# A change to a kernel

A Trainium2 kernel in raw Bass. Each change is traced through the code before it is run; then its result is given, and at the end why.

## The inputs

The reference program's inputs, by name, type and shape:

~~~text
L0_attn_a_x: float32 [4, 256, 512]
L0_attn_a_Wqkv: float32 [512, 384]
L0_attn_a_bqkv: float32 [384]
L0_attn_a_Wo: float32 [128, 512]
L0_attn_a_bo: float32 [512]
L0_attn_b_wq: float32 [512, 512]
L0_attn_b_wk: float32 [512, 512]
L0_attn_b_wv: float32 [512, 512]
L0_attn_b_wo: float32 [512, 512]
L0_ffn_qweight: int32 [512, 256]
L0_ffn_scale: float32 [512, 1]
L0_ffn_zero: float32 [512, 1]
L0_ffn_bias: float32 [512]
~~~

## The kernel

This version passes the check below. Parts that the changes do not touch are left out, as marked.

~~~python
from contextlib import ExitStack
import numpy as np
import concourse.bass as bass
from concourse import mybir
F32 = mybir.dt.float32
F32R = mybir.dt.float32r
BF16 = mybir.dt.bfloat16
I32 = mybir.dt.int32
ALU = mybir.AluOpType
ACT = mybir.ActivationFunctionType
AX = mybir.AxisListType.X
P = 128
B, S, C = 4, 256, 512
NT = S // P
KT = C // P
DA = C // 4
H, HD = 32, 16
THETA = 10000.0
EPS = 1e-5
UH = P // HD
NU = B * KT
GH = 4
NG = UH // GH
Q_PARTS = (0, 0, 0, 1, 1, 2)
K_PARTS = (0, 1, 2, 0, 1, 0)
KROWS = HD * len(Q_PARTS)
SROWS = KROWS + 2
QK_SLOTS = 4
V_SLOTS = 3
XN_SLOTS = 4
MROWS = P - SROWS
BANKS = 8
BANK = 512
DMA_SCRATCH = 512
def rope_tables():
    inv = 1.0 / THETA ** (np.arange(0, HD, 2)[:HD // 2].astype(np.float32) / HD)
    f = np.outer(np.arange(S), inv).astype(np.float32)
    pair = (np.arange(P) % HD) // 2
    sign = np.where(np.arange(P) % 2 == 0, -1.0, 1.0).astype(np.float32)
    cos = np.cos(f).T[pair]
    sin = np.sin(f).T[pair] * sign[:, None]
    return np.ascontiguousarray(np.stack([cos, sin], 1).astype(np.float32))
def mask_rows():
# ... lines 44 to 54 left out
    half = np.tile(rows.view(np.uint32) >> 16, (1, 1, NT)).astype(np.uint16)
    return np.ascontiguousarray(half).view(np.int32)
PLAN = [
# ... lines 58 to 172 left out
    ("MK", 14, 0), ("MX", 15, 1, 1), ("OS", 1, 0), ("VP", 7, 0), ("MT", 15), ("M1", 15), ("M2", 15), ("SM", 15),
    ("ST", 14, 1), ("VP", 7, 1), ("EX", 14, 1), ("MK", 14, 1), ("VV", 7), ("T", 4, 2, 1), ("TH", 4, 2, 1),
    ("T", 4, 2, 0), ("TH", 4, 2, 0), ("TL", 4, 2, 0), ("BA", 4, 2, 1), ("PV", 14, 0), ("FS", 4, 2, 0), ("NX", 13),
    ("ST", 15, 0), ("OS", 1, 1), ("PV", 14, 1), ("EX", 15, 0), ("ST", 15, 1), ("EX", 15, 1), ("NA", 14), ("NB", 13),
    ("NX", 14), ("NB", 14), ("F", 4, 2, 0), ("FD", 4, 2, 0), ("MK", 15, 0), ("OS", 0, 0), ("MK", 15, 1), ("PV", 15, 0),
    ("PV", 15, 1), ("TL", 4, 2, 1), ("F", 4, 2, 1), ("NA", 15), ("NX", 15), ("NB", 15), ("DH", 3, 0), ("DL", 3, 0),
    ("KP", 4, 0), ("WO", 3, 0), ("DH", 3, 1), ("FS", 4, 2, 1), ("DL", 3, 1), ("WO", 3, 1), ("OD", 3, 0),
    ("LN", 4, 3, 0), ("RS", 4, 3, 0), ("NO", 4, 3, 0), ("OD", 3, 1), ("LN", 4, 3, 1), ("RS", 4, 3, 1), ("BA", 4, 3, 0),
    ("KP", 5, 1), ("T", 4, 3, 0), ("TH", 4, 3, 0), ("TL", 4, 3, 0), ("NO", 4, 3, 1), ("KP", 7, 2), ("T", 4, 3, 1),
# ... lines 182 to 184 left out
READ_BY = {"WT": "WC", "T": "TL", "QK": "QC", "QV": "VC", "SA": "AE", "VA": "AC", "ET": "EC", "OA": "OC", "WA": "WD",
           "F": "FD", "PJ": "RO", "VP": "VV", "MT": "M2", "PV": "NA", "WO": "OD"}
PAIRS = ("PJ", "VP", "PV")
def bank_turns():
    bank_of, before, owner, pool, turn = {}, {}, [None] * BANKS, range(BANKS), 1
    last_s = max(i for i, st in enumerate(PLAN) if st[0] == "S")
    for i, st in enumerate(PLAN):
        k = st[0]
        if k == "S" and k not in before:
            before[k], pool = [o for o in owner[:3] if o], range(3, BANKS)
        if k == "ST" and k not in before:
            before[k], pool = [o for o in owner[3:6] if o], range(6, BANKS)
        if i == last_s:
            pool, owner[:3] = [*pool, 0, 1, 2], [("MX", *st[1:3], t) for t in (0, 1, 1)]
        if k == "KP":
            bank_of[st], before[st] = 5, owner[5] if len(pool) == BANKS else ("EX", NU - 1, NG - 1)
            continue
        if k not in READ_BY or (k in PAIRS and st[2]):
            continue
        bank = pool[turn % len(pool)]
        turn += 1
        bank_of[st], before[st] = bank, owner[bank]
        owner[bank] = (READ_BY[k], *(st[1:2] if k in PAIRS else st[1:]))
    return bank_of, before
def xt_turns():
    slot_of, before, readers, pieces = {}, {}, {}, {}
    for st in PLAN:
        if st[0] not in ("T", "DH"):
            continue
        s, b, t = st[1:] if st[0] == "T" else (5, *st[1:])
        slot = (b % 2, b % 2, 2, 0, 1)[s - 1]
        slot_of[st], before[st] = slot, readers.get((slot, t), [])
        readers[slot, t] = {1: [("QK", b), ("QV", b)], 2: [("F", 2, b, t)], 4: [("F", 4, b, t)], 5: [("WO", b, t)],
                            3: [("PJ", 4 * b + m, 1) for m in range(KT)] + [("VP", 2 * b + i, 1) for i in range(2)]}[s]
    return slot_of, before
def hybrid_block_kernel(nc, x, Wqkv, bqkv, Wo, bo, wq, wk, wv, wo, qweight, scale, zero, bias, rope, mask, out):
    nth, count = {}, {}
    for st in PLAN:
        nth[st] = count.get(st[0], 0)
        count[st[0]] = nth[st] + 1
    bank_of, bank_before = bank_turns()
    xt_of, xt_before = xt_turns()
    norms = [st for st in PLAN if st[0] == "NO"]
    split = {st[1:3] for st in PLAN if st[0] == "RS" and len(st) == 4}
    with ExitStack() as ctx:
        def sb(name, shape, dt, where=ctx):
            return where.enter_context(nc.sbuf_tensor(name, shape, dt))
        def sem(name):
            return ctx.enter_context(nc.semaphore(name))
        psum = ctx.enter_context(nc.psum_tensor("psum", [P, BANKS * BANK], F32))
        def bank(k, n=1):
            return psum[:, k * BANK:(k + n) * BANK]
# ... lines 237 to 248 left out
        QK = sb("QK", [P, QK_SLOTS, 2, UH, S], BF16)
        V = sb("V", [P, V_SLOTS, NT, 2 * UH, 2 * HD], F32)
        X = sb("X", [P, B, NT, C], F32)
# ... lines 252 to 260 left out
        XN = sb("XN", [P, XN_SLOTS, C], F32)
        O = sb("O", [P, KT, S], F32)
# ... lines 263 to 274 left out
        mv_sign = sb("mv_sign", [P, NT, 2], F32)
        mv_eps = sb("mv_eps", [P, NT, 2], F32)
        minus_half = sb("minus_half", [P, NT], F32)
        bqkv_c = sb("bqkv_c", [P, 4], F32)
# ... lines 279 to 281 left out
        EA = sb("EA", [P, NT, S], F32)
# ... lines 283 to 287 left out
        E = sb("E", [P, 2, GH * 3 * P], F32)
        TR = sb("TR", [P, NG * S], F32)
        TN = sb("TN", [P, S], F32)
        inv_o = sb("inv_o", [P, NG, S // 32], F32)
        parts = sb("parts", [P, 2, 3, 2 * S], BF16)
        SH = sb("SH", [P, 2, 2 * S], F32)
        CC = sb("CC", [P, 2, 2 * S], F32)
        nmax = sb("nmax", [P, 2, UH, NT], F32)
        mrow = sb("mrow", [UH * NT, 2, 2, P], BF16)
        scratch = nc.dram_tensor("qk_parts", (2, 3, 2, P, S), BF16, kind="Internal").ap()
        done = {k: sem(f"done_{k}") for k in count if k not in ("D", "KP", "QM", "SS", "SL", "SM", "OS")}
        loaded = {st[1:]: sem("loaded_" + "_".join(map(str, st[1:]))) for st in PLAN if st[0] == "D"}
        consts_ready, consts_cleared, v_ones, ln_consts = (sem(n) for n in ("consts", "cleared", "v_ones", "ln_consts"))
        parts_stored = [sem(f"parts_stored{i}") for i in range(2)]
        qk_loaded = [sem(f"qk_loaded{i}") for i in range(QK_SLOTS)]
        m_loaded = [sem(f"m_loaded{i}") for i in range(2)]
        out_done = sem("out_done")
        dve_link, pool_link = sem("dve_link"), sem("pool_link")
        def upto(*st):
            return nth[st] + 1
        def last_of(*sts):
            return max(nth[st] + 1 for st in sts)
        def stack_loads(u):
            return 16 * (2 + (2 * len(Q_PARTS) + 1) * (u // QK_SLOTS) + 2 * len(Q_PARTS))
        def queries(u):
            return QK[:, u % QK_SLOTS, 0]
        def keys(u):
            return QK[:, u % QK_SLOTS, 1]
        def values(v):
            return V[:, V_SLOTS - 1 - v % V_SLOTS]
        def xt_half(xt, st):
            t = st[-1]
            return xt[:, xt_of[st], :, t * P:(t + 1) * P]
        part_of = (slice(0, 2 * DA), slice(2 * DA, 3 * DA))
        def blocks(ps):
            return ps.rearrange("p (k n) -> p k n", n=P)
        def rows(w):
            return w.rearrange("(k p) n -> p k n", p=P)
# ... lines 326 to 329 left out
        def _(sp):
            for st in PLAN:
                k = st[0]
                if k == "D":
# ... lines 334 to 348 left out
                    elif what == "bias_f":
                        sp.dma_start(bias_f[:], bias.partition_broadcast(P)).then_inc(here, 16)
                    elif what == "wo1":
                        sp.dma_start(wo1[:], Wo).then_inc(here, 16)
# ... lines 353 to 356 left out
                elif k == "SS":
                    u = st[1]
                    sp.wait_ge(done["P3"], upto("P3", u))
                    if u >= 2:
                        sp.wait_ge(qk_loaded[(u - 2) % QK_SLOTS], stack_loads(u - 2))
                    sp.dma_start(scratch[u % 2].rearrange("c a d t -> d (c a) t"),
                                 parts[:, u % 2].rearrange("p c (a t) -> p (c a) t", a=2)
                                 ).then_inc(parts_stored[u % 2], 16)
                elif k == "QM":
                    slot = st[1]
                    if slot == QK_SLOTS - 1:
                        sp.wait_ge(done["QK"], B)
                        sp.wait_ge(done["QV"], B)
# ... lines 370 to 372 left out
                    for a in range(2):
                        sp.dma_start(QK[KROWS:P, slot, a].bitcast(I32),
                                     mask[:, a:a + 1, :].to_broadcast((P - KROWS, UH, S // 2))
                                     ).then_inc(qk_loaded[slot], 16)
                elif k == "SL":
                    u = st[1]
                    sp.wait_ge(parts_stored[u % 2], 16 * (u // 2 + 1))
                    if u >= QK_SLOTS:
                        sp.wait_ge(done["ST"], upto("ST", u - QK_SLOTS, NG - 1))
                        sp.dma_start(queries(u)[KROWS:SROWS].bitcast(I32),
                                     mask[0:2, 0:1, :].to_broadcast((2, UH, S // 2))
                                     ).then_inc(qk_loaded[u % QK_SLOTS], 16)
                    elif u == QK_SLOTS - 1:
                        sp.wait_ge(done["QK"], B)
                        sp.wait_ge(done["QV"], B)
# ... lines 388 to 390 left out
                    for a, (stack, which) in enumerate(((queries(u), Q_PARTS), (keys(u), K_PARTS))):
                        for row, c in enumerate(which):
                            sp.dma_start(stack[row * HD:(row + 1) * HD],
                                         scratch[u % 2, c, a].rearrange("(h d) t -> d h t", d=HD)
                                         ).then_inc(qk_loaded[u % QK_SLOTS], 16)
                elif k == "SM":
                    u = st[1]
                    sp.wait_ge(done["M1"], upto("M1", u))
                    sp.wait_ge(done["M2"], upto("M2", u))
                    for r in range(2):
                        sp.dma_start(queries(u)[KROWS + r:KROWS + r + 1].rearrange("p h (t q) -> p (h t) q", t=NT),
                                     mrow[:, u % 2, r]).then_inc(m_loaded[u % 2], 16)
                elif k == "OS":
                    b, t = st[1:]
# ... lines 405 to 408 left out
        def _(pool):
            links = [0]
            def link(ins):
                links[0] += 1
                ins.then_inc(pool_link, 1)
                pool.wait_ge(pool_link, links[0])
# ... lines 415 to 417 left out
            nc.gpsimd.memset(mv_sign[:, :, 1], 1.0).then_inc(ln_consts, 1)
            nc.gpsimd.memset(mv_eps[:, :, 0], 0.0).then_inc(ln_consts, 1)
            nc.gpsimd.memset(mv_eps[:, :, 1], EPS).then_inc(ln_consts, 1)
            nc.gpsimd.memset(minus_half[:], -0.5).then_inc(ln_consts, 1)
            pool.wait_ge(consts_cleared, 2)
            for m in (ident, ident_h):
                nc.gpsimd.affine_select(out=m[:], in_=m[:], compare_op=ALU.not_equal, fill=1.0, base=0,
                                        pattern=[[-1, P]], channel_multiplier=1).then_inc(consts_ready, 1)
            for v in range(V_SLOTS - 1):
                nc.gpsimd.memset(values(v)[:, :, :, HD:], 1.0).then_inc(v_ones, 1)
            pool.wait_ge(ln_consts, 5)
            pool.wait_ge(v_ones, V_SLOTS - 1)
            for st in PLAN:
                k = st[0]
                if k == "RS":
                    s, b = st[1:3]
                    ts = slice(st[3], st[3] + 1) if len(st) == 4 else slice(0, NT)
                    sl = (s - 1) * B + b
                    pool.wait_ge(done["LN"], last_of(*[("LN", s, b, t) for t in range(NT)[ts]]))
                    link(nc.gpsimd.tensor_tensor(mv[:, sl, ts], mv[:, sl, ts], mv_sign[:, ts], ALU.mult))
                    link(nc.gpsimd.tensor_tensor(mv[:, sl, ts], mv[:, sl, ts], mv_eps[:, ts], ALU.add))
                    link(nc.gpsimd.tensor_tensor(rstd[:, sl, ts], mv[:, sl, ts, 1], minus_half[:, ts], ALU.pow))
                    nc.gpsimd.tensor_tensor(offset[:, sl, ts], mv[:, sl, ts, 0], rstd[:, sl, ts], ALU.mult
                                            ).then_inc(done[k], 1)
                elif k == "BA":
                    s, b, t = st[1:]
                    pool.wait_ge(loaded["bias_o" if s == 1 else "bias_f",], 16)
                    pool.wait_ge(done["NO"], upto("NO", s, b, t))
                    nc.gpsimd.tensor_tensor(X[:, b, t], X[:, b, t], (bias_o if s == 1 else bias_f)[:], ALU.add
                                            ).then_inc(done[k], 1)
                elif k == "VL":
                    pool.wait_ge(done["VH"], 1)
                    nc.gpsimd.tensor_tensor(wqkv_lo[:, :, part_of[1]], wqkv_raw[:, :, part_of[1]],
                                            wqkv_hi[:, :, part_of[1]].bitcast(F32), ALU.subtract).then_inc(done[k], 1)
                elif k == "WL":
                    m, part = st[1], slice(2 * st[2], 2 * st[2] + 2)
                    pool.wait_ge(done["WH"], upto("WH", *st[1:]))
# ... lines 455 to 460 left out
                elif k == "RP":
                    u = st[1]
                    pool.wait_ge(loaded["table",], 16)
                    pool.wait_ge(done["RO"], upto("RO", u))
                    sh = SH[:, u % 2].rearrange("p (a t) -> p a t", a=2)
                    link(nc.gpsimd.tensor_tensor(sh, sh, table[:, 1:2, :].to_broadcast((P, 2, S)), ALU.mult))
                    nc.gpsimd.tensor_tensor(SH[:, u % 2], SH[:, u % 2], CC[:, u % 2], ALU.add).then_inc(done[k], 1)
                elif k == "R1":
                    u = st[1]
                    pool.wait_ge(done["P1"], upto("P1", u))
                    nc.gpsimd.tensor_tensor(SH[:, u % 2], SH[:, u % 2], parts[:, u % 2, 0], ALU.subtract
                                            ).then_inc(done[k], 1)
                elif k == "MK":
# ... lines 474 to 481 left out
        def _(act):
            def copy(out_, in_):
                return nc.scalar.activation(out_, in_, ACT.Copy)
            for st in PLAN:
# ... lines 486 to 494 left out
                elif k == "WC":
                    act.wait_ge(done["WT"], upto("WT", st[1]))
                    copy(wf[:, st[1]], bank(bank_of["WT", st[1]]).bitcast(BF16)[:, 0:C]).then_inc(done[k], 1)
                elif k == "NO":
                    s, b, t = st[1:]
                    n, sl = nth[st], (s - 1) * B + b
                    act.wait_ge(done["RS"], last_of(("RS", s, b, t) if (s, b) in split else ("RS", s, b)))
                    if n >= XN_SLOTS:
                        act.wait_ge(done["T"], upto("T", *norms[n - XN_SLOTS][1:]))
                    more = {"accum_out": row_sum[:, s // 2 - 1, b, t:t + 1]} if s in (2, 4) else {}
                    nc.scalar.activation(XN[:, n % XN_SLOTS], X[:, b, t], ACT.Identity, bias=offset[:, sl, t:t + 1],
                                         scale=rstd[:, sl, t:t + 1], **more).then_inc(done[k], 1)
                elif k == "TH":
                    tr = ("T", *st[1:])
                    act.wait_ge(done["T"], upto(*tr))
                    for reader in xt_before[tr]:
                        act.wait_ge(done[reader[0]], upto(*reader))
                    copy(xt_half(XT_hi, tr), blocks(bank(bank_of[tr]))).then_inc(done[k], 1)
                elif k == "DH":
                    b, t = st[1:]
                    act.wait_ge(done["NB"], last_of(*[("NB", KT * b + m) for m in range(KT)]))
                    for reader in xt_before[st]:
                        act.wait_ge(done[reader[0]], upto(*reader))
                    copy(xt_half(XT_hi, st), O[:, :, t * P:(t + 1) * P]).then_inc(done[k], 1)
                elif k == "QC":
                    b = st[1]
                    act.wait_ge(loaded["bqkv",], 16)
                    act.wait_ge(done["QS"], 1)
                    act.wait_ge(done["QK"], upto("QK", b))
                    if b >= 2:
                        act.wait_ge(done["SA"], upto("SA", b - 2))
                    ps = bank(bank_of["QK", b])
                    for i in range(2):
                        last = nc.scalar.activation(qkT[:, b % 2, i], ps[:, i * S:(i + 1) * S], ACT.Identity,
                                                    bias=bqkv_c[:, (3, 1)[i]:(4, 2)[i]],
                                                    scale=1.0 if i else float(DA) ** -0.5)
                    last.then_inc(done[k], 1)
                elif k == "VC":
                    b = st[1]
                    act.wait_ge(loaded["bqkv",], 16)
                    act.wait_ge(done["QV"], upto("QV", b))
                    if b:
                        act.wait_ge(done["VA"], upto("VA", b - 1))
                    nc.scalar.activation(vT[:], bank(bank_of["QV", b])[:, 0:S], ACT.Identity, bias=bqkv_c[:, 2:3]
                                         ).then_inc(done[k], 1)
                elif k == "AC":
                    b = st[1]
                    act.wait_ge(done["VA"], upto("VA", b))
                    if b:
                        act.wait_ge(done["OA"], upto("OA", b - 1))
                    copy(va[:].rearrange("p t d -> p (t d)"), bank(bank_of["VA", b])[:, 0:NT * DA]).then_inc(done[k], 1)
                elif k == "AE":
                    b = st[1]
                    act.wait_ge(done["AM"], upto("AM", b))
                    if b:
                        act.wait_ge(done["ET"], upto("ET", b - 1))
                    if b >= 2:
                        act.wait_ge(done["AI"], upto("AI", b - 2))
                    ps = bank(bank_of["SA", b])
                    for t in range(NT):
                        last = nc.scalar.activation(EA[:, t], ps[:, t * S:(t + 1) * S], ACT.Exp,
                                                    bias=nmax_a[:, b % 2, t:t + 1],
                                                    accum_out=sum_a[:, b % 2, t:t + 1])
                    last.then_inc(done[k], 1)
                elif k == "EC":
                    b = st[1]
                    act.wait_ge(done["ET"], upto("ET", b))
                    if b:
                        act.wait_ge(done["OA"], upto("OA", b - 1))
                    copy(ETs[:].rearrange("p k q -> p (k q)"), bank(bank_of["ET", b])).then_inc(done[k], 1)
                elif k == "OC":
                    b = st[1]
                    act.wait_ge(done["OA"], upto("OA", b))
                    if b:
                        act.wait_ge(done["WA"], upto("WA", b - 1, NT - 1))
                    copy(OTa[:], bank(bank_of["OA", b])[:, 0:S]).then_inc(done[k], 1)
                elif k == "P1":
                    u = st[1]
                    act.wait_ge(done["RP"], upto("RP", u))
                    if u >= 2:
                        act.wait_ge(parts_stored[u % 2], 16 * (u // 2))
                    copy(parts[:, u % 2, 0], SH[:, u % 2]).then_inc(done[k], 1)
                elif k == "P2":
                    u = st[1]
                    act.wait_ge(done["R1"], upto("R1", u))
                    copy(parts[:, u % 2, 1], SH[:, u % 2]).then_inc(done[k], 1)
                elif k == "VV":
                    v = st[1]
                    act.wait_ge(done["VP"], upto("VP", v, NT - 1))
# ... lines 584 to 588 left out
                    copy(values(v)[:, :, :, 0:HD],
                         bank(bank_of["VP", v, 0]).rearrange("p (t h d) -> p t h d", t=NT, d=HD)).then_inc(done[k], 1)
                elif k == "M1":
                    u = st[1]
                    act.wait_ge(done["MT"], upto("MT", u))
                    if u >= 2:
                        act.wait_ge(m_loaded[u % 2], 32 * (u // 2))
                    copy(mrow[:, u % 2, 0], bank(bank_of["MT", u])[0:UH * NT, 0:P]).then_inc(done[k], 1)
                elif k == "EX":
                    n = nth[st]
# ... lines 599 to 601 left out
                    nc.scalar.activation(E[:, n % 2], bank(3, 3), ACT.Exp, scale=float(HD) ** -0.5
                                         ).then_inc(done[k], 1)
        @block.vector
        def _(dve):
            links = [0]
            def link(ins):
                links[0] += 1
                ins.then_inc(dve_link, 1)
                dve.wait_ge(dve_link, links[0])
            for st in PLAN:
                k = st[0]
                if k == "DQ":
                    dve.wait_ge(loaded["q",], 16)
                    w = w_int[:].rearrange("p k (i e) -> p k i e", e=2)
                    nc.vector.tensor_scalar(w[:, :, :, 0], q_int[:], 4, 15, ALU.logical_shift_right, ALU.bitwise_and)
                    link(nc.vector.tensor_scalar(w[:, :, :, 1], q_int[:], 15, None, ALU.bitwise_and))
                    nc.vector.tensor_copy(w_f[:], w_int[:]).then_inc(done[k], 1)
                elif k == "QL":
                    dve.wait_ge(done["QH"], 1)
                    nc.vector.tensor_tensor(wqkv_lo[:, :, part_of[0]], wqkv_raw[:, :, part_of[0]],
                                            wqkv_hi[:, :, part_of[0]].bitcast(F32), ALU.subtract).then_inc(done[k], 1)
                elif k == "QS":
                    dve.wait_ge(loaded["bqkv",], 16)
                    nc.vector.tensor_scalar(bqkv_c[:, 3:4], bqkv_c[:, 0:1], float(DA) ** -0.5, None, ALU.mult
                                            ).then_inc(done[k], 1)
                elif k == "DS":
                    dve.wait_ge(loaded["zs",], 32)
                    nc.vector.scalar_tensor_tensor(shift_r[:], zero_r[:], -1.0, scale_r[:], ALU.mult, ALU.mult
                                                   ).then_inc(done[k], 1)
                elif k == "LN":
# ... lines 632 to 635 left out
                    else:
                        made_x = {2: ("WD", b, t), 3: ("FD", 2, b, t), 4: ("OD", b, t)}[s]
                        dve.wait_ge(done[made_x[0]], upto(*made_x))
                    link(nc.vector.bn_stats(stats[:, n % 2], X[:, b, t]))
                    nc.vector.bn_aggr(mv[:, sl, t], stats[:, n % 2]).then_inc(done[k], 1)
                elif k == "TL":
                    tr = ("T", *st[1:])
                    dve.wait_ge(done["TH"], upto("TH", *st[1:]))
                    nc.vector.tensor_tensor(xt_half(XT_lo, tr), blocks(bank(bank_of[tr])),
                                            xt_half(XT_hi, tr).bitcast(F32), ALU.subtract).then_inc(done[k], 1)
                elif k == "DL":
                    hi, t = ("DH", *st[1:]), st[2]
                    dve.wait_ge(done["DH"], upto(*hi))
                    nc.vector.tensor_tensor(xt_half(XT_lo, hi), O[:, :, t * P:(t + 1) * P],
                                            xt_half(XT_hi, hi).bitcast(F32), ALU.subtract).then_inc(done[k], 1)
                elif k == "AM":
                    b = st[1]
                    dve.wait_ge(done["SA"], upto("SA", b))
                    if b >= 2:
                        dve.wait_ge(done["AE"], upto("AE", b - 2))
                    nc.vector.tensor_reduce(nmax_a[:, b % 2], bank(bank_of["SA", b]).rearrange(
                        "p (t k) -> p t k", t=NT), AX, ALU.max, negate=True).then_inc(done[k], 1)
                elif k == "AI":
                    b = st[1]
                    dve.wait_ge(done["AE"], upto("AE", b))
                    nc.vector.reciprocal(inv_a[:, b % 2], sum_a[:, b % 2]).then_inc(done[k], 1)
                elif k == "WD":
                    b, t = st[1:]
                    dve.wait_ge(done["WA"], upto("WA", b, t))
                    dve.wait_ge(done["BA"], upto("BA", 1, b, t))
                    dve.wait_ge(done["AI"], upto("AI", b))
                    nc.vector.scalar_tensor_tensor(X[:, b, t], bank(bank_of["WA", b, t]), inv_a[:, b % 2, t:t + 1],
                                                   X[:, b, t], ALU.mult, ALU.add).then_inc(done[k], 1)
                elif k == "FS":
                    s, b, t = st[1:]
                    dve.wait_ge(done["BA"], upto("BA", s, b, t))
                    dve.wait_ge(done["DS"], 1)
                    nc.vector.scalar_tensor_tensor(X[:, b, t], shift_r[:], row_sum[:, s // 2 - 1, b, t:t + 1],
                                                   X[:, b, t], ALU.mult, ALU.add).then_inc(done[k], 1)
                elif k == "FD":
                    s, b, t = st[1:]
                    dve.wait_ge(loaded["zs",], 32)
                    dve.wait_ge(done["F"], upto("F", s, b, t))
                    prod = bank(bank_of["F", s, b, t])
                    link(nc.vector.tensor_tensor(prod, prod, scale_r[:], ALU.mult))
                    dve.wait_ge(done["FS"], upto("FS", s, b, t))
                    nc.vector.tensor_tensor(X[:, b, t], X[:, b, t], prod, ALU.add).then_inc(done[k], 1)
                elif k == "OD":
                    b, t = st[1:]
                    dve.wait_ge(done["WO"], upto("WO", b, t))
                    nc.vector.tensor_tensor(X[:, b, t], X[:, b, t], bank(bank_of["WO", b, t]), ALU.add
                                            ).then_inc(done[k], 1)
                elif k == "RO":
                    u = st[1]
                    dve.wait_ge(loaded["table",], 16)
                    dve.wait_ge(done["PJ"], upto("PJ", u, 1))
                    if u >= 2:
                        dve.wait_ge(done["RP"], upto("RP", u - 2))
                        dve.wait_ge(done["P3"], upto("P3", u - 2))
                    ps = bank(bank_of["PJ", u, 0])
                    nc.vector.stream_shuffle(SH[:, u % 2], ps, [i ^ 1 for i in range(32)])
                    nc.vector.tensor_tensor(CC[:, u % 2].rearrange("p (a t) -> p a t", a=2),
                                            ps.rearrange("p (a t) -> p a t", a=2),
                                            table[:, 0:1, :].to_broadcast((P, 2, S)), ALU.mult).then_inc(done[k], 1)
                elif k == "P3":
                    u = st[1]
                    dve.wait_ge(done["P2"], upto("P2", u))
                    nc.vector.tensor_tensor(parts[:, u % 2, 2], SH[:, u % 2], parts[:, u % 2, 1], ALU.subtract
                                            ).then_inc(done[k], 1)
                elif k == "MX":
                    u, g, t = st[1:]
                    dve.wait_ge(done["S"], upto("S", u, g, t))
                    if u >= 2:
                        dve.wait_ge(done["MT"], upto("MT", u - 2))
                    nc.vector.tensor_reduce(nmax[:, u % 2, g::NG, t],
                                            (bank(1, 2) if t else bank(0)).rearrange("p (h k) -> p h k", h=GH), AX, ALU.max,
                                            negate=True).then_inc(done[k], 1)
                elif k == "M2":
                    u = st[1]
                    dve.wait_ge(done["M1"], upto("M1", u))
                    nc.vector.tensor_tensor(mrow[:, u % 2, 1], bank(bank_of["MT", u])[0:UH * NT, 0:P], mrow[:, u % 2, 0],
                                            ALU.subtract).then_inc(done[k], 1)
                elif k == "NA":
                    u = st[1]
                    dve.wait_ge(done["PV"], last_of(*[("PV", u, g) for g in range(NG)]))
                    if u:
                        dve.wait_ge(done["NX"], upto("NX", u - 1))
                    link(nc.vector.transpose(TR[:], bank(bank_of["PV", u, 0])))
                    nc.vector.reciprocal(inv_o[:], TR[:].rearrange("p (g i d) -> p g i d", g=NG, d=2 * HD)[:, :, :, HD]
                                         ).then_inc(done[k], 1)
                elif k == "NX":
# ... lines 727 to 730 left out
                    tr = TR[:].rearrange("p (g i d) -> p i g d", g=NG, d=2 * HD)
                    nc.vector.tensor_tensor(TN[:].rearrange("p (i g d) -> p i g d", g=NG, d=HD), tr[:, :, :, 0:HD],
                                            inv_o[:].rearrange("p g i -> p i g").unsqueeze(3).to_broadcast(
                                                (P, S // 32, NG, HD)), ALU.mult).then_inc(done[k], 1)
                elif k == "NB":
                    u = st[1]
                    b, m = divmod(u, KT)
                    dve.wait_ge(done["NX"], upto("NX", u))
                    if m == 0 and b:
                        dve.wait_ge(done["DL"], last_of(*[("DL", b - 1, t) for t in range(NT)]))
                    nc.vector.transpose(O[:, m], TN[:]).then_inc(done[k], 1)
        @block.tensor
        def _(pe):
            def take(st):
                if bank_before[st]:
                    reader = bank_before[st]
                    pe.wait_ge(done[reader[0]], upto(*reader))
                return bank(bank_of[st])
            def three_pass(out_, stat, mov, first, last):
                nc.tensor.matmul(out_, stat[0], mov[1], start=first, stop=False)
                nc.tensor.matmul(out_, stat[1], mov[0], start=False, stop=False)
                return nc.tensor.matmul(out_, stat[0], mov[0], start=False, stop=last)
            for st in PLAN:
                k = st[0]
                if k == "KP":
                    pe.wait_ge(consts_ready, 2)
                    ps = take(st)
                    for _ in range(st[1]):
                        nc.tensor.matmul(ps.rearrange("p (j n) -> p j n", n=P), ident_h[:],
                                         ident_h[:].unsqueeze(1).to_broadcast((P, BANK // P, P)), start=True, stop=True)
                elif k == "WT":
                    pe.wait_ge(consts_ready, 2)
                    pe.wait_ge(done["DQ"], 1)
                    ps = take(st).bitcast(BF16)
                    for j in range(KT):
                        last = nc.tensor.transpose(ps[:, j * P:(j + 1) * P], w_f[:, j, st[1] * P:(st[1] + 1) * P],
                                                   ident_h[:])
                    last.then_inc(done[k], 1)
                elif k == "T":
                    pe.wait_ge(consts_ready, 2)
                    no = ("NO", *st[1:])
                    pe.wait_ge(done["NO"], upto(*no))
                    src, ps = XN[:, nth[no] % XN_SLOTS], take(st)
                    for kt in range(KT):
                        last = nc.tensor.transpose(ps[:, kt * P:(kt + 1) * P], src[:, kt * P:(kt + 1) * P], ident[:])
                    last.then_inc(done[k], 1)
                elif k in ("QK", "QV"):
                    b = st[1]
                    slot = xt_of["T", 1, b, 0]
                    pe.wait_ge(done["TL"], last_of(("TL", 1, b, 0), ("TL", 1, b, 1)))
                    low = "QL" if k == "QK" else "VL"
                    pe.wait_ge(done[low], 1)
                    ps = take(st)
                    for i, m in enumerate((0, 1) if k == "QK" else (2,)):
                        for kt in range(KT):
                            last = three_pass(ps[:, i * S:(i + 1) * S],
                                              [w[:, kt, m * DA:(m + 1) * DA] for w in (wqkv_hi, wqkv_lo)],
                                              [xt[:, slot, kt] for xt in (XT_hi, XT_lo)], kt == 0, kt == KT - 1)
                    last.then_inc(done[k], 1)
                elif k == "SA":
                    b = st[1]
                    pe.wait_ge(done["QC"], upto("QC", b))
                    ps = take(st)
                    for t in range(NT):
                        last = nc.tensor.matmul(ps[:, t * S:(t + 1) * S], qkT[:, b % 2, 0, t * P:(t + 1) * P],
                                                qkT[:, b % 2, 1], start=True, stop=True)
                    last.then_inc(done[k], 1)
# ... lines 798 to 811 left out
                elif k == "OA":
                    pe.wait_ge(done["EC"], upto("EC", st[1]))
                    pe.wait_ge(done["AC"], upto("AC", st[1]))
                    ps = take(st)
                    for kt in range(NT):
                        last = nc.tensor.matmul(ps[:, 0:S], va[:, kt], ETs[:, kt], start=kt == 0, stop=kt == NT - 1)
                    last.then_inc(done[k], 1)
                elif k == "WA":
                    b, t = st[1:]
                    pe.wait_ge(loaded["wo1",], 16)
                    pe.wait_ge(done["OC"], upto("OC", b))
                    nc.tensor.matmul(take(st), OTa[:, t * P:(t + 1) * P], wo1[:], start=True, stop=True
                                     ).then_inc(done[k], 1)
                elif k == "F":
                    s, b, t = st[1:]
                    slot, tok = xt_of[("T", s, b, t)], slice(t * P, (t + 1) * P)
                    pe.wait_ge(done["TL"], upto("TL", s, b, t))
                    if nth[st] == 0:
                        pe.wait_ge(done["WC"], KT)
                    ps = take(st)
                    for kt in range(KT):
                        nc.tensor.matmul(ps, XT_lo[:, slot, kt, tok], wf[:, kt], start=kt == 0, stop=False)
                        last = nc.tensor.matmul(ps, XT_hi[:, slot, kt, tok], wf[:, kt], start=False, stop=kt == KT - 1)
                    last.then_inc(done[k], 1)
                elif k == "PJ":
                    u, a = st[1:]
                    b, m = divmod(u, KT)
                    pe.wait_ge(done["TL"], last_of(("TL", 3, b, 0), ("TL", 3, b, 1)))
                    if b == 0:
                        pe.wait_ge(done["WL"], last_of(("WL", a, 0), ("WL", a, 1)))
                    ps = bank(bank_of["PJ", u, 0]) if a else take(st)
                    for kt in range(KT):
                        last = three_pass(ps[:, a * S:(a + 1) * S],
                                          [w[:, a, kt, m * P:(m + 1) * P] for w in (wb_hi, wb_lo)],
                                          [xt[:, 2, kt] for xt in (XT_hi, XT_lo)], kt == 0, kt == KT - 1)
                    last.then_inc(done[k], 1)
                elif k == "VP":
                    v, t = st[1:]
                    b, m = divmod(v, 2)
                    pe.wait_ge(done["TL"], last_of(("TL", 3, b, 0), ("TL", 3, b, 1)))
                    if b == 0:
                        pe.wait_ge(done["WL"], last_of(("WL", 2, 0), ("WL", 2, 1)))
                    ps = bank(bank_of["VP", v, 0]) if t else take(st)
                    for kt in range(KT):
                        last = three_pass(ps[:, t * S:(t + 1) * S],
                                          [xt[:, 2, kt, t * P:(t + 1) * P] for xt in (XT_hi, XT_lo)],
                                          [w[:, 2, kt, m * S:(m + 1) * S] for w in (wb_hi, wb_lo)],
                                          kt == 0, kt == KT - 1)
                    last.then_inc(done[k], 1)
                elif k == "S":
                    u, g, t = st[1:]
                    n = u * NG + g
                    pe.wait_ge(qk_loaded[u % QK_SLOTS], stack_loads(u))
                    if n:
                        pe.wait_ge(done["MX"], upto("MX", *divmod(n - 1, NG), t))
                    elif t == 0:
                        for reader in bank_before[k]:
                            pe.wait_ge(done[reader[0]], upto(*reader))
                    q, kk, width = queries(u), keys(u), (t + 1) * P
                    ps = bank(1, 2) if t else bank(0)
                    for j in range(GH):
                        h = NG * j + g
                        if t:
                            nc.tensor.matmul(ps[:, j * S:j * S + P], q[0:KROWS, h, P:S], kk[0:KROWS, h, 0:P],
                                             start=True, stop=True)
                        last = nc.tensor.matmul(ps[:, (j + 1) * width - P:(j + 1) * width], q[:, h, t * P:width],
                                                kk[:, h, t * P:width], start=True, stop=True)
                    last.then_inc(done[k], 1)
                elif k == "MT":
                    u = st[1]
                    pe.wait_ge(done["MX"], last_of(*[("MX", u, g, t) for g in range(NG) for t in range(NT)]))
                    ps = take(st)
                    nc.tensor.transpose(ps[0:UH * NT, 0:P], nmax[:, u % 2].rearrange("p h t -> p (h t)"), ident[:]
                                        ).then_inc(done[k], 1)
                elif k == "ST":
                    u, g = st[1:]
                    n = u * NG + g
                    pe.wait_ge(m_loaded[u % 2], 32 * (u // 2 + 1))
                    if n:
                        pe.wait_ge(done["EX"], upto("EX", *divmod(n - 1, NG)))
                    else:
                        for reader in bank_before[k]:
                            pe.wait_ge(done[reader[0]], upto(*reader))
                    q, kk = queries(u), keys(u)
                    for j in range(GH):
                        h = NG * j + g
                        nc.tensor.matmul(bank(3, 2)[:, j * S:(j + 1) * S], kk[0:SROWS, h, 0:P], q[0:SROWS, h, :],
                                         start=True, stop=True)
                        last = nc.tensor.matmul(bank(5)[:, j * P:(j + 1) * P], kk[0:SROWS, h, P:S], q[0:SROWS, h, P:S],
                                                start=True, stop=True)
                    last.then_inc(done[k], 1)
                elif k == "PV":
                    u, g = st[1:]
                    n = u * NG + g
                    pe.wait_ge(done["MK"], upto("MK", u, g))
                    pe.wait_ge(done["VV"], upto("VV", u // 2))
                    ps = (bank(bank_of["PV", u, 0]) if g else take(st))[:, g * S:(g + 1) * S]
                    for kt in range(NT):
                        for j in range(GH):
                            at = j * S if kt == 0 else GH * S + j * P
                            last = nc.tensor.matmul(ps[j * 32:(j + 1) * 32, kt * P:S],
                                                    values(u // 2)[:, kt, (u % 2) * UH + NG * j + g],
                                                    E[:, n % 2, at:at + S - kt * P],
                                                    start=kt == 0, stop=kt == NT - 1, skip_group_check=True)
                    last.then_inc(done[k], 1)
                elif k == "WO":
                    b, t = st[1:]
                    pe.wait_ge(done["DL"], upto("DL", b, t))
                    if b == 0:
                        pe.wait_ge(done["WL"], last_of(("WL", 3, 0), ("WL", 3, 1)))
                    ps = take(st)
                    slot, tok = xt_of["DH", b, t], slice(t * P, (t + 1) * P)
                    for kt in range(KT):
                        last = three_pass(ps, [xt[:, slot, kt, tok] for xt in (XT_hi, XT_lo)],
                                          [w[:, 3, kt] for w in (wb_hi, wb_lo)], kt == 0, kt == KT - 1)
                    last.then_inc(done[k], 1)
_INS = ["L0_attn_a_x", "L0_attn_a_Wqkv", "L0_attn_a_bqkv", "L0_attn_a_Wo", "L0_attn_a_bo", "L0_attn_b_wq",
        "L0_attn_b_wk", "L0_attn_b_wv", "L0_attn_b_wo", "L0_ffn_qweight", "L0_ffn_scale", "L0_ffn_zero",
        "L0_ffn_bias"]
def kernel(**inputs):
    import concourse.bacc as bacc
    from concourse.bass_utils import run_bass_kernel_spmd
    nc = bacc.Bacc("TRN2", target_bir_lowering=False, num_devices=1, dynamic_dma_scratch_size=DMA_SCRATCH)
# ... lines 935 to 937 left out
    args = [nc.dram_tensor(n, a.shape, mybir.dt.from_np(a.dtype), kind="ExternalInput").ap()
            for n, a in arrays.items()]
    out = nc.dram_tensor("out", (B, S, C), F32, kind="ExternalOutput").ap()
# ... lines 941 to 944 left out
~~~

## The check

Each version is built for the chip and then run in the instruction-level simulator with its race detector on. The run must end, and the outputs must be finite and agree with the reference within bounds. A version can fail by a data race, a semaphore race, a deadlock, NaN or inf, wrong values, a read of memory that it has not written, or a refusal by the build. The simulator fills memory that was never written with NaN and refuses most reads of bytes that still belong to an earlier tile.

## Change 1, to the kernel above

~~~diff
--- before.py
+++ after.py
@@ -535,6 +535,7 @@
                     act.wait_ge(done["QV"], upto("QV", b))
                     if b:
                         act.wait_ge(done["VA"], upto("VA", b - 1))
+                    nc.scalar.activation(SH[:, 0], X[:, 0, 0], ACT.Square, bias=mv_eps[:, 0, 0:1], accum_out=mv_eps[:, 0, 1:2])
                     nc.scalar.activation(vT[:], bank(bank_of["QV", b])[:, 0:S], ACT.Identity, bias=bqkv_c[:, 2:3]
                                          ).then_inc(done[k], 1)
                 elif k == "AC":
@@ -683,8 +684,8 @@
                 elif k == "OD":
                     b, t = st[1:]
                     dve.wait_ge(done["WO"], upto("WO", b, t))
-                    nc.vector.tensor_tensor(X[:, b, t], X[:, b, t], bank(bank_of["WO", b, t]), ALU.add
-                                            ).then_inc(done[k], 1)
+                    nc.vector.scalar_tensor_tensor(X[:, b, t], X[:, b, t], 1.0, bank(bank_of["WO", b, t]), ALU.mult, ALU.add,
+                                                   accum_out=mv_eps[:, 0, 0:1]).then_inc(done[k], 1)
                 elif k == "RO":
                     u = st[1]
                     dve.wait_ge(loaded["table",], 16)
~~~

### Trace

1. Hunk 1, ACT branch "VC": one added activation, `SH[:, 0] <- Square(X[:, 0, 0] + mv_eps[:, 0, 0:1])`, with `accum_out=mv_eps[:, 0, 1:2]`. It runs for every b, always on slot 0 and token tile 0. Hunk 2, DVE branch "OD": `tensor_tensor` becomes `scalar_tensor_tensor(X, 1.0, WO bank, mult, add)` with `accum_out=mv_eps[:, 0, 0:1]`. No semaphore, PSUM bank or wait is added; the `then_inc(done[k], 1)` stays in both branches.

2. Operands. `SH` is [P, 2, 512] F32 and `X[:, 0, 0]` is [P, 512], so the shapes agree. `mv_eps` is [P, NT, 2] F32, so each of the two slices is [P, 1]. The OD instruction has one PSUM input and one SBUF input, and the Trainium skill allows VectorE at most one PSUM tensor input. (X*1.0)+bank equals the old sum, so X itself is unchanged by hunk 2. Bias and accumulator are fp32 with start partition 0. Nothing here is a visible reason for a refusal.

3. Who owns `mv_eps`? Pool writes it once: `memset(mv_eps[:, :, 0], 0.0)` and `memset(mv_eps[:, :, 1], EPS)`, then `pool.wait_ge(ln_consts, 5)`. Every "RS" reads it: `mv[:, sl, ts] + mv_eps[:, ts]`. It was a constant, so no later RS wait guards it against a writer. After the change it has two writers, on ACT and on DVE.

4. First trip of VC, b = 0. ACT waits `done["QV"]`; QV waits TL(1,0,0) and TL(1,0,1), which follow TH, T, NO and RS(1,0). The memsets are therefore before the first read and write, and nothing unwritten is read from `mv_eps`. The accumulator then puts a sum of 512 squares in place of EPS = 1e-5. An RS ordered after it, such as RS(2,0) through LN(2,0), WD, WA and OC, adds that sum to the variance. The sum is non-negative, so the pow stays finite, but rstd for tile 0 is far too small. That is a values fault by itself.

5. VC's other operands. BA(1,0,0) on Pool writes `X[:, 0, 0]` after waiting only for the bias load and `NO`; VC waits on neither BA nor WD. For b = 1, VC waits QV(1) and VA(0), while WD(0,0) on DVE writes `X[:, 0, 0]` after WA(0,0), BA and AI(0). None of VC's printed waits names that WD. `SH[:, 0]` is likewise written by RO for even u, whose waits name PJ, RP and P3, never VC. Whether some PLAN order closes each of these depends on entries left out, so they remain possible races.

6. OD's accumulator against RS can be tested with printed entries: `("OD", 3, 0), ("LN", 4, 3, 0), ("RS", 4, 3, 0), ("NO", 4, 3, 0), ("OD", 3, 1), ("LN", 4, 3, 1), ("RS", 4, 3, 1)`. RS(4,3,0) has length 4, so ts = slice(0, 1), and Pool reads `mv_eps[:, 0:1]`, including element [0, 0]. Its only cross-engine wait is `done["LN"]` for LN(4,3,0).

7. DVE, after issuing LN(4,3,0), reaches OD(3,1). Does OD(3,1) wait for that Pool read? Its sole wait is `dve.wait_ge(done["WO"], upto("WO", b, t))`. WO(3,1) stands in PLAN before RS(4,3,0) and needs DL(3,1) and a bank reader. `take` waits only on readers of earlier bank owners, and RS is no bank reader in `READ_BY`. PE therefore reaches WO(3,1) without RS(4,3,0). Between the two ODs, DVE's LN also waits on OD(3,0), not on RS.

8. So on `mv_eps[:, 0, 0]`, Pool's read in RS(4,3,0) and DVE's write in OD(3,1) both come after LN(4,3,0) and have no path between them in either direction. The Trainium skill says the engines run in parallel and synchronize only through semaphores; none links this pair. The opposite direction is also absent: OD(3,1) does not wait for `done["RS"]`, and RS(4,3,0) waits for LN(4,3,0) alone. The question stays open and becomes a finding.

9. The other reader, RS(4,3,1), uses ts = slice(1, 2), so it misses tile 0 and adds nothing. The links in RS order Pool's own instructions only.

10. Ranking: the OD/RS pair on `mv_eps` is an unordered read and write shown entirely by printed lines; the VC accesses to X, SH and `mv_eps` are likely further ones, possibly met earlier. Corrupted EPS gives finite wrong values, but those are compared only at the end, after the race detector has watched the run. The forecast is a data race.

Verdict before the run: it fails with a data race (chance of passing: 2 in 100).

### Result

The version failed with a data race.

~~~text
RaceCondition: Single-core race (core 0)
WRITE(mv_eps) without proper synchronization with prior op READ(mv_eps) which is Pool instruction #32, but this WRITE is only synchronized with Pool instructions through #30.
Prior Instruction I-509 :  PL TensorTensor wait:S[pool_link]>=10 out=[dt.float32@mv_set+8:[[64, 128], [1, 4]]] in=[dt.float32@mv_set+8:[[64, 128], [1, 4]], dt.float32@mv_eps_set:[[4, 128], [1, 4]]] op=AluOpType.add  update:S[pool_link]++1
Current Instruction I-959 : ACT Activation wait:S[done_QV]>=1 out=[dt.float32@SH_set:[[1024, 128], [1, 512]], dt.float32@mv_eps_set+1:[[4, 128], [1, 1]]] in=[dt.float32@X_set:[[4096, 128], [1, 512]], dt.float32@mv_eps_set:[[4, 128], [1, 1]], 1, 0] func=ActivationFunctionType.Square 
~~~

## Trying a fix

The message names a pair that the trace did not test: Pool #32, the `mv_eps` add of an RS (`mv` offset 8, so slot 2, likely RS(1,2)), and the first VC's `Square`, I-959, whose `accum_out` writes element 1. The write is synchronized with Pool only through #30. VC(0) follows RS(1,0) through QV, not RS(1,2). The `accum_out` argument set it off; OD's has the same slip against RS(4,3,0). Both sums need a cell of their own: `mv[:, b, 0]` is dead after RS(1,b), `mv[:, 2 * B + b, t]` before OD(b,t). In VC, `SH` and `X[:, 0, 0]` lack order against RO, RP, BA and WD. `Square` therefore belongs in NO(1,b,0), before BA's wait, on tile `X[:, b, 0]`, with its `XN` slot as dump and a link before the slot is rewritten.

~~~diff
--- before.py
+++ after.py
@@ -303,5 +303,5 @@
         m_loaded = [sem(f"m_loaded{i}") for i in range(2)]
         out_done = sem("out_done")
-        dve_link, pool_link = sem("dve_link"), sem("pool_link")
+        dve_link, pool_link, act_link = sem("dve_link"), sem("pool_link"), sem("act_link")
         def upto(*st):
             return nth[st] + 1
@@ -481,4 +481,9 @@
         @block.scalar
         def _(act):
+            links = [0]
+            def link(ins):
+                links[0] += 1
+                ins.then_inc(act_link, 1)
+                act.wait_ge(act_link, links[0])
             def copy(out_, in_):
                 return nc.scalar.activation(out_, in_, ACT.Copy)
@@ -502,4 +507,7 @@
                     if n >= XN_SLOTS:
                         act.wait_ge(done["T"], upto("T", *norms[n - XN_SLOTS][1:]))
+                    if s == 1 and t == 0:
+                        link(nc.scalar.activation(XN[:, n % XN_SLOTS], X[:, b, 0], ACT.Square, bias=mv_eps[:, 0, 0:1],
+                                                  accum_out=mv[:, b, 0, 1:2]))
                     more = {"accum_out": row_sum[:, s // 2 - 1, b, t:t + 1]} if s in (2, 4) else {}
                     nc.scalar.activation(XN[:, n % XN_SLOTS], X[:, b, t], ACT.Identity, bias=offset[:, sl, t:t + 1],
@@ -536,5 +544,4 @@
                     if b:
                         act.wait_ge(done["VA"], upto("VA", b - 1))
-                    nc.scalar.activation(SH[:, 0], X[:, 0, 0], ACT.Square, bias=mv_eps[:, 0, 0:1], accum_out=mv_eps[:, 0, 1:2])
                     nc.scalar.activation(vT[:], bank(bank_of["QV", b])[:, 0:S], ACT.Identity, bias=bqkv_c[:, 2:3]
                                          ).then_inc(done[k], 1)
@@ -686,5 +693,5 @@
                     dve.wait_ge(done["WO"], upto("WO", b, t))
                     nc.vector.scalar_tensor_tensor(X[:, b, t], X[:, b, t], 1.0, bank(bank_of["WO", b, t]), ALU.mult, ALU.add,
-                                                   accum_out=mv_eps[:, 0, 0:1]).then_inc(done[k], 1)
+                                                   accum_out=mv[:, 2 * B + b, t, 0:1]).then_inc(done[k], 1)
                 elif k == "RO":
                     u = st[1]
~~~

`mv_eps` is read-only again, so EPS and the zero bias survive. NO waits for RS before the square sum lands, and OD follows RS(3,b) through NO, T, TL, the projections and WO. BA waits for NO, whose increment comes after `Square`. No SBUF is added, and the one new semaphore is raised and awaited by ACT alone. What remains is the accumulator form of OD, which the failing run never reached; a pass is likely. Chance of passing: 88 in 100.

The patched version passed the check.

The pass bears out giving both sums dead `mv` cells, which cures the race on `mv_eps`; it was not run on a chip. No hunk was tested alone. The cause's "lack order" is partly a guess: WD(0,0) follows VC(0) through WA(0,0), and RO and RP follow it in turn through LN(2,0,0). Left-out `PLAN` entries decide BA(1,0,0) and the later trips of VC. Given up: `Square` in VC on `X[:, 0, 0]`, now in NO on `X[:, b, 0]` before BA. No printed line reads either sum in the patched version.

## Why change 1 failed

The deciding rule is from the Trainium skill: engines run in parallel and synchronize only through semaphores. Before the change `pool.wait_ge(ln_consts, 5)` sufficed, because nothing wrote `mv_eps` after it.

A chip could therefore add the sum of squares as epsilon to batch 2's first tile. An RS ordered after VC that covers tile 0 gets it for certain (not run).

The trace in hindsight. The outcome was reached through another pair: the trace ranked OD(3,1) against RS(4,3,0), while the run stopped at VC(0). Step 3 held the real cause, "no later RS wait guards it against a writer", and step 10 listed VC's `mv_eps` access as "possibly met earlier", but that pair was never traced. Step 5 left the pairs on X and SH to left-out `PLAN` entries; they stay open, except that WD, RO and RP follow VC(0). The OD pair is not confirmed by a run; in the patched version both accumulators go to `mv`, so neither pair on `mv_eps` remains.

To carry over. When a change makes any instruction, through its main or its accumulator output, write a buffer that another engine reads as a constant, check each new write against each read of the same elements: one of the two must wait for the other, directly or through other engines. Initialisation waits do not order new writes.
